# A change to a kernel

A Trainium2 kernel in raw Bass. Each change is traced through the code before it is run; then its result is given, and at the end why.

## The inputs

The reference program's inputs, by name, type and shape:

~~~text
x: float32 [512, 1024]
src: int32 [8192]
dst: int32 [8192]
L0_gnn_W_hh: float32 [2048, 1024]
L0_gnn_b_hh: float32 [1024]
L0_gnn_W_oo: float32 [2048, 1024]
L0_gnn_b_oo: float32 [1024]
L0_gnn_W_ho: float32 [2048, 1024]
L0_gnn_b_ho: float32 [1024]
L0_gnn_W_a: float32 [1024, 1]
L0_gnn_b_a: float32 [1]
L0_gnn_W_hn: float32 [2048, 1024]
L0_gnn_b_hn: float32 [1024]
L0_gnn_W_on: float32 [2048, 1024]
L0_gnn_b_on: float32 [1024]
L1_gnn_W: float32 [1024, 1024]
L1_gnn_b: float32 [1024]
~~~

## The kernel

This version passes the check below. Parts that the changes do not touch are left out, as marked.

~~~python
from contextlib import ExitStack
import concourse.bass as bass
from concourse import mybir
P = 128
FB = 512
ALU = mybir.AluOpType
ACT = mybir.ActivationFunctionType
AX = mybir.AxisListType
F32 = mybir.dt.float32
F32R = mybir.dt.float32r
U16 = mybir.dt.uint16
BF16 = mybir.dt.bfloat16
# ... lines 13 to 15 left out
E_HH, E_OO = 256, 1280
NH = 128
EPS = 1e-5
TINY = 1e-30
BIG = 1e30
def gnn_kernel(nc, x, src, dst, W_hh, b_hh, W_oo, b_oo, W_ho, b_ho, W_a, b_a,
               W_hn, b_hn, W_on, b_on, W1t, b1, out):
    N, D = x.shape
    E = src.shape[0]
    NM = N // P
    KT = D // P
    NN = D // FB
    ET = E // P
    T_HH, T_OO = E_HH // P, E_OO // P
    T_HO = ET - T_HH - T_OO
    EARLY = T_HH + T_OO
    assert NM == 4 and KT == 8 and NN == 2 and N == FB and NH == P
    with ExitStack() as ctx:
        def sem(name):
            return ctx.enter_context(nc.semaphore(name))
        BASE = 16512
        assert BASE >= nc.sbuf_base
        at = {}
        def sb(name, shape, dt, size=None, over=None, shift=0):
            width = mybir.dt.size(dt)
            for n in shape[1:]:
                width *= n
            if over is None:
                off = at.get("end", BASE)
                at["end"] = off + -(-(size or width) // 32) * 32
            else:
                off = at[over] + shift
            at[name] = off
            return nc.alloc_sbuf_tensor_at(name, shape, dt, offset=off)
        actT_h = sb("actT_h", [P, KT, N], F32R)
        actT_l = sb("actT_l", [P, KT, N], F32R)
        hrow = sb("hrow", [P, NM, D], F32)
        ring_h = sb("ring_h", [P, KT, FB], F32R)
        ring_l = sb("ring_l", [P, KT, FB], F32R)
        RAW = 8
        raw = sb("raw", [P, RAW, FB], F32)
        GB = 8
        gath = sb("gath", [P, GB, D], F32)
        logit_d = sb("logit_d", [P, 3, NM, N], F32)
        count_d = sb("count_d", [P, 3, NM, N], U16)
        OS = 4
        G, TC = 8, 7
# ... lines 63 to 76 left out
        code = sb("code", [ET, 1], F32)
        GROUPS = {g: -(-ET // g) for g in (G, TC)}
        pow8 = sb("pow8", [1, G, G + 3], F32)
# ... lines 80 to 85 stand in the diff
        tabl_i = sb("tabl_i", [P, ET, 2], U32)
        hh_i = sb("hh_i", [P, 2 * T_HH], I32)
        lgh = sb("lgh", [P, T_HH, NN], F32)
# ... lines 89 to 98 left out
        nmx = sb("nmx", [P, NM], F32)
        den3 = sb("den3", [P, NM, 3], F32)
        den = sb("den", [P, NM], F32)
# ... lines 102 to 107 stand in the diff
        rs_t = sb("rs_t", [P, NM], F32)
# ... lines 109 to 116 stand in the diff
        attT_l = sb("attT_l", [P, NM, N], F32R, over="logit_d", shift=8 * NM * N)
        mask_b = [sb("mask_ho", [P, NM, N], BF16, over="bias2"),
                  sb("mask_oo", [P, NM, N], BF16, over="bias2", shift=4 * D),
# ... lines 120 to 123 left out
        ps = ctx.enter_context(nc.psum_tensor("ps", [P, 8, FB], F32))
        tab_a = nc.dram_tensor("tab_a", [2 * N, D], F32).ap()
        tab_b = nc.dram_tensor("tab_b", [2 * N, D], F32).ap()
        h_d = nc.dram_tensor("h_d", [N, D], F32).ap()
# ... lines 128 to 132 left out
        s_raw = [sem(f"raw_loaded{i}") for i in range(RAW)]
        s_high = sem("w_high_ready")
        s_low = sem("w_low_ready")
        s_slot = sem("w_slots_free")
        s_bank = sem("table_banks_done")
        s_copied = sem("table_banks_free")
# ... lines 139 to 143 left out
        s_gconst = sem("consts_made")
# ... lines 145 to 147 left out
        s_h = sem("h_rows")
        s_hd = sem("h_stored")
        s_hrow = sem("h_reloaded")
# ... lines 151 to 160 stand in the diff
        s_tl = sem("transposed_low")
        s_idxT = sem("edges_transposed")
        s_spanok = sem("edge_blocks_ready")
        s_idxok = sem("edges_ready")
        s_ga = [sem(f"gathered_src{i}") for i in range(GB)]
        s_g = [sem(f"gathered{i}") for i in range(GB)]
        s_cdone = sem("counts_ready")
        s_ccopy = sem("counts_copied")
        s_edge = sem("gather_slots_free")
# ... lines 170 to 175 stand in the diff
        s_exp = sem("exp_done")
        s_rden = sem("row_sums_ready")
        s_att = sem("attention_ready")
# ... lines 179 to 191 left out
        def passes(hi, lo, mh, ml):
            return ((hi, mh), (hi, ml), (lo, mh))
        block = ctx.enter_context(nc.Block())
# ... lines 195 to 204 stand in the diff
        TP_H = KT
        TP_ATT = TP_H + NM
        TP_Z = TP_ATT + KT
        def chunk_done(eng, q):
            eng.wait_ge(s_slot, KT + q * KT + KT)
        @block.sync
        def _(sp):
# ... lines 212 to 219 stand in the diff
            load_chunk(W_ho, 0, 0, 0)
            for m in range(NM):
                sp.wait_ge(s_h, m + 1)
                sp.dma_start(h_d[m * P:(m + 1) * P, :], hrow[:, m, :]).then_inc(s_hd, 16)
# ... lines 224 to 226 left out
            for n in range(NN):
                for half in range(2):
                    load_chunk(W_hh, half * D, n, CH_HH + 2 * n + half)
# ... lines 230 to 243 stand in the diff
                    i = n * NM + m
                    sp.wait_ge(s_out, i + 1)
                    sp.dma_start(out[m * P:(m + 1) * P, n * FB:(n + 1) * FB], topsum[:, m, n * FB:(n + 1) * FB]).then_inc(s_outst[i], 16)
            for i in range(2 * NM):
                sp.wait_ge(s_outst[i], 16)
        @block.gpsimd
        def _(pool):
            nc.gpsimd.iota(iota_f[:, :], [[1, N]], base=0, channel_multiplier=0,
                           allow_small_or_imprecise_dtypes=True).then_inc(s_gconst, 1)
# ... lines 253 to 255 left out
            nc.gpsimd.affine_select(out=ident[:, :], in_=ident[:, :], compare_op=ALU.not_equal, fill=1.0,
                                    base=0, pattern=[[-1, P]], channel_multiplier=1).then_inc(s_gconst, 1)
            pool.wait_ge(s_gconst, 3)
            nc.gpsimd.tensor_copy(ident_b[:, :], ident[:, :]).then_inc(s_gconst, 1)
            nc.gpsimd.iota(rowid[:, :], [[P, NM]], base=0, channel_multiplier=1,
                           allow_small_or_imprecise_dtypes=True).then_inc(s_gconst, 1)
            for j in range(G):
# ... lines 263 to 268 stand in the diff
            pool.dma_start(ba[:, :], b_a.rearrange("(a d) -> a d", a=1).partition_broadcast(P)).then_inc(s_const, 16)
            def bias(place, b):
                pool.dma_start(bias2[:, place, :], b.rearrange("(a d) -> a d", a=1).partition_broadcast(P)).then_inc(s_bias, 16)
# ... lines 272 to 274 left out
            pool.wait_ge(s_hd, 16 * NM)
# ... lines 276 to 292 left out
            def gather_add(q, kinds):
                c = USE[q, 0]
                pool.wait_ge(s_ga[c % GB], c // GB * 16 + 16)
                pool.indirect_dma_start(out=gath[:, c % GB, :], out_offset=None, in_=tab_b[0:kinds * N, :],
                                        in_offset=bass.IndirectOffsetOnAxis(ap=tabl_i[:, q, 1:2], axis=0),
                                        compute_op=ALU.add).then_inc(s_g[c % GB], 16)
# ... lines 299 to 301 left out
            def kinds_of(q):
                return 1 if q < T_HO else 2
            LAG = 2
# ... lines 305 to 311 stand in the diff
            pool.wait_ge(s_copied, NM + NM * 4)
            for q in range(FIRST):
                if q in PLAIN:
                    gather_dst(q, 1)
                else:
                    gather_add(q, 1)
            bias(0, b_hh)
            for q in range(FIRST, TG):
                if q == T_HO:
                    tables_landed(2)
                gather_src(q, kinds_of(q))
                if q in PLAIN:
                    gather_dst(q, kinds_of(q))
                if q - LAG >= FIRST and q - LAG not in PLAIN:
                    gather_add(q - LAG, kinds_of(q - LAG))
            for q in range(TG - LAG, TG):
                if q not in PLAIN:
                    gather_add(q, 2)
            pool.wait_ge(s_ohu, OS + 2 * ET)
            for i in range(4):
                pool.wait_ge(s_st[i], 16 * (len(TABLES) + 2))
# ... lines 333 to 341 left out
        def bank_done(eng, q, m):
            if m < NM - 1:
                eng.wait_ge(s_bank, TABLES.index(q) * (NM - 1) + m + 1)
            else:
                chunk_done(eng, q)
        FIRST_COUNTS, LOOP_COUNTS = 1, 3
        COUNT_AT = {(4, 0): (48,), (4, 1): (49,), (4, 2): (50,), (4, 3): (51,), (4, 6): (52, 53), (4, 7): (54, 55),
                    (5, 2): (56, 57), (5, 3): (58, 59), (5, 4): (60, 61), (5, 7): (62, 63)}
# ... lines 350 to 381 stand in the diff
        def _(act):
            for j, e in enumerate((src, dst)):
                rows = e.rearrange("(t p) -> t p", p=P)
                to = 0
                for first, n in ((EARLY, T_HO), (T_HH, T_OO), (0, T_HH)):
                    act.dma_start(rows_i[to:to + n, j, :], rows[first:first + n, :]).then_inc(s_idx, 16)
# ... lines 388 to 395 left out
            for m in range(NM):
                act.wait_ge(s_norm, m + 1)
                nc.scalar.activation(hrow[:, m, :], hrow[:, m, :], ACT.Relu).then_inc(s_h, 1)
            def high(dst, b, count):
                act.wait_ge(s_tp, count)
                nc.scalar.copy(dst, ps[:, b, :]).then_inc(s_th, 1)
# ... lines 402 to 409 stand in the diff
                nc.scalar.copy(count_d[:, t, :, :], ps[:, 0:NM, :]).then_inc(s_ccopy, 1)
            def table(q, m):
                n, r = q % NN, (N if q >= CH_OO else 0) + m * P
# ... lines 413 to 426 left out
            def copy_top(c):
                chunk_done(act, CH_EDGE + c)
                for m in NODE[0][c][3]:
# ... lines 430 to 433 left out
                    nc.scalar.copy(stage[:, i % 4, :], ps[:, NM + m, :]).then_inc(s_copied, 1)
                    act.wait_ge(s_copied, NM + len(TABLES) * NM + i + 1)
                    act.dma_start(top_d[m * P:(m + 1) * P, n * FB:(n + 1) * FB], stage[:, i % 4, :]).then_inc(s_st[i % 4], 16)
            def logit_parts(q):
                act.wait_ge(s_oh, ET + ORDER[q] + 1)
                s = SLOT[q]
                for i in (1, 2, 0):
                    ins = nc.scalar.mul(onehot[:, s, 1 + i, :], onehot[:, s, 1, :], lgs[:, i, q:q + 1])
# ... lines 442 to 468 stand in the diff
            for q in range(CH_EDGE + 4):
                edge_chunk(q)
            for p in LAST_SUMS:
                logit_parts(p)
            q = CH_EDGE + 4
            act.wait_ge(s_edge, TG + GB)
            act.wait_ge(s_hrow, 16 * NM)
# ... lines 476 to 478 left out
            for k in range(NM):
                for t in range(3):
                    nc.scalar.activation(logit_d[:, t, k, :], logit_d[:, t, k, :], ACT.Exp,
                                         bias=nmx[:, k:k + 1]).then_inc(s_exp, 1)
            for k in range(NM):
                act.wait_ge(s_rden, k + 1)
                nc.scalar.mul(logit_d[:, 0, k, :], logit_d[:, 0, k, :], rden[:, k:k + 1]).then_inc(s_att, 1)
                if k == 0:
                    copy_top(3)
            for k in range(NM):
                high(attT_h[:, k, :], k, TP_H + k + 1)
# ... lines 490 to 499 stand in the diff
            q += 4
            rounds(q * KT, (q + 1) * KT)
            root(2)
            for m in range(NM):
                act.wait_ge(s_norm, NM + m + 1)
                nc.scalar.activation(hrow_h[:, m, :], topsum[:, m, :], ACT.Relu).then_inc(s_hr_h, 1)
            for k in range(KT):
                high(actT_h[:, k, :], k, TP_Z + k + 1)
            rounds((q + 1) * KT, (q + 2) * KT)
        @block.tensor
# ... lines 510 to 516 stand in the diff
                    skip_runtime_bounds_check_because="the codes are packed on the chip, 3 bits each")[1][0]
            def accumulate(code, t, s, parts):
                lo = code >> (3 * t)
                def block(j):
                    for i in range(parts):
                        mm = nc.tensor.matmul(ps[:, bass.ds((lo + j) & 3, 1), :].rearrange("p a n -> p (a n)"),
# ... lines 523 to 532 left out
            def open_masked(t, made):
                pe.wait_ge(s_mask, made)
                for b in range(NM):
                    nc.tensor.matmul(ps[:, b, :], ident_b[:, :], mask_b[t][:, b, :], start=True, stop=False, skip_group_check=True)
            def close_banks(done):
                for b in range(NM):
                    mm = nc.tensor.matmul(ps[:, b, :], zeros_r[:, 0:P], zeros_r[:, :], start=False, stop=True, skip_group_check=True)
                mm.then_inc(done, 1)
            pe.wait_ge(s_h, NM)
            for k in range(KT):
                for m in range(NM):
                    mm = nc.tensor.transpose(ps[:, k, m * P:(m + 1) * P], hrow[:, m, k * P:(k + 1) * P], ident[:, :])
                mm.then_inc(s_tp, 1)
            pe.wait_ge(s_tl, TP_H)
            pe.wait_ge(s_idxT, 1)
            for j in range(3):
                nc.tensor.transpose(ps[:, 0, j * ET:(j + 1) * ET], rows_f[:, j, :], ident[0:ET, 0:ET])
            nc.tensor.transpose(ps[0:1, 1, 0:ET], code[:, :], ident[0:ET, 0:ET]).then_inc(s_idxT, 1)
            def product(b, pairs):
# ... lines 552 to 562 stand in the diff
                        for i, (w, v) in enumerate(passes(actT_h[:, k, m * P:(m + 1) * P], actT_l[:, k, m * P:(m + 1) * P],
                                                          ring_h[:, k, :], ring_l[:, k, :])):
                            mm = nc.tensor.matmul(ps[:, first + m, :], w, v, start=(k == 0 and i == 0),
                                                  stop=(k == KT - 1 and i == 2))
                        if counted and k == KT - 1 and m < NM - 1:
                            mm.then_inc(s_bank, 1)
# ... lines 569 to 576 stand in the diff
                    reg[0] = codes(g0 + k // 4, G)
                for j in range(2):
                    t = 2 * k + j
                    pe.wait_ge(s_oh, g0 * G + t + 1)
                    accumulate(reg[0], t % G, t % OS, 1)
# ... lines 582 to 593 left out
            def hh_transposes(k):
                if k in (5, 7):
                    if k == 5:
                        pe.wait_ge(s_spanok, 1)
                        for i in range(2 * T_HH):
                            pe.wait_ge(s_hg[i], 16)
# ... lines 600 to 606 stand in the diff
                                mm = nc.tensor.transpose(ps[:, b, c:c + P], gath[:, NM + 2 * t + f // KT, f % KT * P:(f % KT + 1) * P], ident[:, :])
                        mm.then_inc(s_ftp, 1)
# ... lines 609 to 663 stand in the diff
            for c, (_, _, _, ms) in enumerate(NODE[0]):
                free = None
                if waits[c]:
                    free = lambda m: pe.wait_ge(s_copied, waits[c] + (m if c == 0 else 0))
                chunk(q + c, NM, ms, free, before=lambda k: sums(SUMS_AT.get((q + c, k), ())))
            sums(LAST_SUMS)
            pe.wait_ge(s_kfree, 3 * NM)
            q += 4
            for m in range(NM):
                pe.wait_ge(s_att, m + 1)
                for k in range(NM):
                    mm = nc.tensor.transpose(ps[:, k, m * P:(m + 1) * P], logit_d[:, 0, m, k * P:(k + 1) * P], ident[:, :])
# ... lines 676 to 679 left out
            for f in range(KT):
                if f == 1:
                    pe.wait_ge(s_copied, base + 8)
                if f == 3:
                    pe.wait_ge(s_adj, 1)
                    for m in range(NM):
                        for k in range(NM):
                            mm = nc.tensor.matmul(ps[:, 6, m:m + 1], adj[:, k, m * P:(m + 1) * P], ones[:, :], start=(k == 0), stop=(k == NM - 1))
                    mm.then_inc(s_deg, 1)
                if f == 6:
                    pe.wait_ge(s_dinv, 1)
                    for m in range(NM):
                        for k in range(NM):
                            mm = nc.tensor.matmul(ps[:, 7, m:m + 1], adj[:, k, m * P:(m + 1) * P], dinv[:, k:k + 1], start=(k == 0), stop=(k == NM - 1))
# ... lines 694 to 699 left out
            pe.wait_ge(s_tl, TP_Z)
            for c, (_, _, n, ms) in enumerate(NODE[1][:3]):
                chunk(q + c, n * NM, ms)
# ... lines 703 to 709 stand in the diff
                    if m == NM - 1:
                        mm.then_inc(s_slot, 1)
                    elif k == KT - 1:
                        mm.then_inc(s_updbank, 1)
# ... lines 714 to 716 left out
            for k in range(NM):
                pe.wait_ge(s_hr_l, NM + k + 1)
                for f in range(NM):
                    c = slice(f * P, (f + 1) * P)
                    for i, (w, v) in enumerate(passes(hrow_h[:, k, c], hrow_l[:, k, c], adj_h[:, k, :], adj_l[:, k, :])):
                        mm = nc.tensor.matmul(ps[:, f, :], w, v, start=(k == 0 and i == 0), stop=(k == NM - 1 and i == 2))
                    if k == NM - 1:
                        mm.then_inc(s_tp, 1)
# ... lines 725 to 728 left out
            pe.wait_ge(s_tl, TP_Z + KT)
            chunk(q, 0, range(NM))
# ... lines 731 to 737 stand in the diff
                mm.then_inc(s_lastbank, 1)
        @block.vector
        def _(dve):
            dve.sem_inc(s_low, RAW)
            dve.sem_inc(s_copied, NM)
            dve.sem_inc(s_edge, GB)
            chain = [0]
            def step(ins):
                chain[0] += 1
                ins.then_inc(s_v, 1)
                dve.wait_ge(s_v, chain[0])
# ... lines 749 to 778 left out
            for m in range(NM):
                norm(m, gath[:, m, :], hrow[:, m, :]).then_inc(s_norm, 1)
            def low(dst, high, b, count):
# ... lines 782 to 788 stand in the diff
            step(nc.vector.tensor_scalar(span_b[:, :], span[:, :], float(P), None, ALU.is_ge))
            for b in range(2, NM):
# ... lines 791 to 794 left out
            nc.vector.scalar_tensor_tensor(out=code[:, :], in0=code[:, :], scalar=4.0, in1=span_b[:, 0:1], op0=ALU.mult, op1=ALU.add)
            nc.vector.tensor_scalar(rows_f[:, 2, :], rows_f[:, 1, :], base[:, 0:1], None, ALU.subtract).then_inc(s_idxT, 1)
# ... lines 797 to 803 stand in the diff
                for m in range(NM):
                    bank_done(dve, q, m)
                    dve.wait_ge(s_st[m], TABLES.index(q) * 16)
                    nc.vector.tensor_tensor(stage[:, m, :], ps[:, NM + m, :], bias2[:, 0 if q < CH_OO else 1, q % NN * FB:(q % NN + 1) * FB],
                                            ALU.add).then_inc(s_copied, 1)
            sums = [0]
            def edge(q):
                c = USE[q, 0]
                if q in PLAIN:
                    d = USE[q, 1]
                    dve.wait_ge(s_ga[c % GB], c // GB * 16 + 16)
                    dve.wait_ge(s_ga[d % GB], d // GB * 16 + 16)
                    nc.vector.tensor_tensor(gath[:, c % GB, :], gath[:, c % GB, :], gath[:, d % GB, :], ALU.add).then_inc(s_sum, 1)
                    sums[0] += 1
                    dve.wait_ge(s_sum, sums[0])
                else:
# ... lines 820 to 829 stand in the diff
                    if t == 0:
                        dve.wait_ge(s_hhc, n + 1)
# ... lines 832 to 850 left out
            def logit_onehots(q):
                dve.wait_ge(s_ohu, SLOT_FREE[q])
                for j, e in ((0, 0), (1, 2)):
# ... lines 854 to 862 stand in the diff
                    dve.wait_ge(s_kind, 1)
                nc.vector.tensor_scalar(mask_b[t][:, :, :], count_d[:, t, :, :], 0.0, -BIG, ALU.is_equal, ALU.mult).then_inc(s_mask, 1)
            def copy_kind(t):
# ... lines 866 to 872 stand in the diff
            dve.wait_ge(s_idxT, 2)
            step(nc.vector.tensor_copy(code_row[:, 0:ET], ps[0:1, 1, 0:ET]))
# ... lines 875 to 880 left out
            nc.vector.tensor_copy(node_f[:, :, :].rearrange("p t j -> p j t"),
                                  ps[:, 0, 0:3 * ET].rearrange("p (j t) -> p j t", j=3)).then_inc(s_spanok, 1)
            dve.wait_ge(s_spanok, 1)
            for a, b, t in ((0, T_HO, 0), (T_HO, TG, 1)):
                step(nc.vector.tensor_scalar(tabl_f[:, a:b, :], node_f[:, a:b, 0:2], float(t * N), None, ALU.add))
# ... lines 886 to 905 stand in the diff
                        hh_edges(q // 2 - 3)
                    if FIRST_COUNTS <= q < FIRST_COUNTS + LOOP_COUNTS:
                        for t in (2 * k, 2 * k + 1):
                            count_onehots((q - FIRST_COUNTS) * 2 * KT + t, t % OS)
                    for t in COUNT_AT.get((q, k), ()):
                        count_onehots(t, t % OS)
                    if (q, k) in INVERSE_AT:
# ... lines 913 to 924 stand in the diff
                        logit_onehots(p)
            for p in LAST_EDGES:
# ... lines 927 to 931 left out
            dve.wait_ge(s_kfree, 3 * NM)
# ... lines 933 to 941 left out
            for k in range(NM):
                for t in range(3):
                    dve.wait_ge(s_exp, 3 * k + t + 1)
                    ins = nc.vector.tensor_tensor_reduce(out=logit_d[:, t, k, :], in0=logit_d[:, t, k, :], in1=count_d[:, t, k, :],
                                                         scale=1.0, scalar=TINY if t == 0 else 0.0, op0=ALU.mult, op1=ALU.add,
# ... lines 947 to 960 left out
            for k in range(NM):
                ins = nc.vector.scalar_tensor_tensor(out=adj[:, k, :], in0=iota_f[:, :], scalar=rowid[:, k:k + 1],
# ... lines 963 to 976 left out
            def update(c):
                _, _, n, ms = NODE[1][c]
# ... lines 979 to 1062 left out
~~~

## The check

Each version is built for the chip and then run in the instruction-level simulator with its race detector on. The run must end, and the outputs must be finite and agree with the reference within bounds. A version can fail by a data race, a semaphore race, a deadlock, NaN or inf, wrong values, a read of memory that it has not written, or a refusal by the build. The simulator fills memory that was never written with NaN and refuses most reads of bytes that still belong to an earlier tile. The race detector takes semaphore waits and drains, with what follows from them, as order. Queue order serves between TensorE's matmuls and transposes, except in the row-tile case below; on another engine it does not order a compute instruction's write after an earlier compute instruction's read, whatever the distance. It also counts as data races, when nothing orders them, two engines on one PSUM bank and 32-partition quadrant, reads included; two matmuls from different row tiles of one tiling mode into one bank and quadrant; and two Pool instructions in which different Q7 cores both read or both write the same 16 partitions, the cores being counted from each operand's start partition. A wait on an engine's compute instruction covers its earlier compute instructions. Most reads of SBUF or PSUM bytes last written under another tensor's name are refused, padding included.

## Change 1, to the kernel above

~~~diff
--- before.py
+++ after.py
@@ -80,6 +80,9 @@
         code_row = sb("code_row", [1, ET + G], F32)
         code_w = sb("code_w", [1, ET + G], F32)
         pack_f = sb("pack_f", [1, G + 3], F32)
+        if at["end"] - at["pow8"] < 4 * N // 2:
+            at["end"] = at["pow8"] + 4 * N // 2
+        newton = sb("newton", [P, N // 2], F32, over="pow8")
         pack_i = {g: sb(f"pack{g}_i", [1, GROUPS[g]], I32) for g in (G, TC)}
         node_f = sb("node_f", [P, ET, 3], F32)
         tabl_f = sb("tabl_f", [P, ET, 2], F32, over="logit_d", shift=20 * P)
@@ -102,6 +105,7 @@
         rden = sb("rden", [P, NM], F32)
         rowid = sb("rowid", [P, NM], F32)
         ones = sb("ones", [P, 1], F32)
+        minus = sb("minus", [P, 1], F32)
         var_e = sb("var_e", [P, NM], F32)
         rs_in = sb("rs_in", [P, NM], F32)
         rs_root = sb("rs_root", [P, NM], F32)
@@ -109,8 +113,8 @@
         dinv = sb("dinv", [P, NM], F32)
         wrow = sb("wrow", [P, NM], F32)
         assert at["end"] <= nc.sbuf_usable_end
-        featT_h = sb("featT_h", [P, 2 * KT, E_HH], F32R, over="hrow")
-        featT_l = sb("featT_l", [P, 2 * KT, E_HH], F32R, over="logit_d")
+        actT = sb("actT", [P, KT, N], F32, over="hrow")
+        featT = sb("featT", [P, 2 * KT, E_HH], F32, over="logit_d")
         hrow_h = sb("hrow_h", [P, NM, D], F32R, over="gath")
         hrow_l = sb("hrow_l", [P, NM, D], F32R, over="gath", shift=4 * NM * D)
         attT_h = sb("attT_h", [P, NM, N], F32R, over="logit_d", shift=4 * NM * N)
@@ -151,10 +155,10 @@
         s_hidx = sem("hh_edges_loaded")
         s_hg = [sem(f"hh_rows_gathered{i}") for i in range(2 * T_HH)]
         s_ftp = sem("hh_transposed_banks")
-        s_fth = sem("hh_transposed_high")
-        s_ftl = sem("hh_transposed_low")
+        s_ft = sem("hh_rows_ready")
         s_hhc = sem("hh_banks_done")
         s_hhd = sem("hh_banks_read")
+        s_whole = sem("h_whole")
         s_norm = sem("h_normed")
         s_tp = sem("transposed_banks")
         s_th = sem("transposed_high")
@@ -170,6 +174,7 @@
         s_sum = sem("edge_rows_summed")
         s_oh = sem("onehots_ready")
         s_ohu = sem("onehot_slots_free")
+        s_seed = sem("inverse_seeds")
         s_kind = sem("kind_counted")
         s_kfree = sem("kind_banks_free")
         s_mx = sem("row_max_ready")
@@ -195,10 +200,14 @@
         CH_HH, CH_OO, CH_EDGE = 4, 8, 12
         TABLES = (0, 1, 2, 3, 8, 9, 10, 11)
         TG = T_HO + T_OO
+        def is_split(q):
+            return not CH_HH <= q < CH_EDGE
+        def nth_split(q):
+            return q if q < CH_HH else q - (CH_EDGE - CH_HH)
         hn, on = (W_hn, (0,)), (W_on, (1, 2, 3))
         NODE = [[(w, r, n, ms) for (w, ms), n in order]
                 for r, order in ((0, ((on, 0), (hn, 0), (hn, 1), (on, 1))), (D, ((hn, 0), (hn, 1), (on, 0), (on, 1))))]
-        PLAIN = [q for q in range(T_HO + T_OO) if q % 2]
+        PLAIN = [q for q in range(T_HO + T_OO) if q % 3]
         USES = [(q, e) for q in range(TG) for e in ((0, 1) if q in PLAIN else (0,))]
         USE = {u: c for c, u in enumerate(USES)}
         ADDED = {q: sum(1 for p in range(q + 1) if p not in PLAIN and USE[p, 0] % GB == USE[q, 0] % GB) for q in range(TG)}
@@ -212,8 +221,12 @@
             for m in range(NM):
                 sp.dma_start(gath[:, m, :], x[m * P:(m + 1) * P, :]).then_inc(s_x[m], 16)
             def load(w, row, n, q, k):
-                sp.wait_ge(s_low, q * KT + k + 1)
-                sp.dma_start(raw[:, k % RAW, :], w[bass.ds(row + k * P, P), n * FB:(n + 1) * FB]).then_inc(s_raw[k % RAW], 16)
+                if q:
+                    if is_split(q - 1):
+                        sp.wait_ge(s_low, RAW + nth_split(q - 1) * KT + k + 1)
+                    else:
+                        sp.wait_ge(s_slot, KT + (q - 1) * KT + k + 1)
+                sp.dma_start(raw[:, k % RAW, :], w[row + k * P:row + (k + 1) * P, n * FB:(n + 1) * FB]).then_inc(s_raw[k % RAW], 16)
             def load_chunk(w, row, n, q):
                 for k in range(KT):
                     load(w, row, n, q, k)
@@ -230,14 +243,13 @@
             for half in range(2):
                 for n in range(NN):
                     load_chunk(W_oo, half * D, n, CH_OO + 2 * half + n)
-            chunk_done(sp, CH_HH + 3)
-            sp.wait_ge(s_hd, 16 * NM)
-            for m in range(NM):
-                sp.dma_start(hrow[:, m, :], h_d[m * P:(m + 1) * P, :]).then_inc(s_hrow, 16)
             q = CH_EDGE
             for w, row, n in [c[:3] for c in NODE[0] + NODE[1]] + [(W1t, 0, n) for n in range(NN)]:
-                for k in range(KT):
-                    load(w, row, n, q, k)
+                load_chunk(w, row, n, q)
+                if q == CH_EDGE:
+                    sp.wait_ge(s_hd, 16 * NM)
+                    for m in range(NM):
+                        sp.dma_start(hrow[:, m, :], h_d[m * P:(m + 1) * P, :]).then_inc(s_hrow, 16)
                 q += 1
             for n in range(NN):
                 for m in range(NM):
@@ -263,6 +275,7 @@
                 nc.gpsimd.memset(pow8[:, j, :], float(8 ** j)).then_inc(s_gconst, 1)
             nc.gpsimd.memset(code_row[:, :], 0.0).then_inc(s_gconst, 1)
             nc.gpsimd.memset(ones[:, :], 1.0).then_inc(s_gconst, 1)
+            nc.gpsimd.memset(minus[:, :], -1.0).then_inc(s_gconst, 1)
             for m in range(NM):
                 pool.wait_ge(s_x[m], 16)
             pool.dma_start(wa_b[:, :], W_a.rearrange("d a -> a d").partition_broadcast(P)).then_inc(s_const, 16)
@@ -305,7 +318,7 @@
             FIRST = 5
             for i in range(4):
                 pool.wait_ge(s_st[i], 32)
-            pool.wait_ge(s_ftp, 2 * KT // 2)
+            pool.wait_ge(s_ftp, KT)
             for q in range(FIRST):
                 gather_src(q, 1)
             tables_landed(1)
@@ -350,32 +363,34 @@
         COUNTED_AT = {(4, 5): 0, (5, 6): 1, (6, 1): 2}
         HH_TILES = (TG, TG + 1)
         SUMS_AT = {(8, 4): HH_TILES[:1], (8, 5): HH_TILES[1:]}
-        SUMS_AT |= {(9 + i, 1 + k): (i * TC + k,) for i in range(3) for k in range(TC)}
-        SUMS_AT |= {(12, k): (21 + 2 * k, 22 + 2 * k) for k in range(KT)}
-        SUMS_AT |= {(13, 1 + k): (37 + k,) for k in range(TC)}
-        SUMS_AT |= {(14, k): (44 + k,) for k in range(KT)}
-        SUMS_AT |= {(15, 2): (52,), (15, 3): (53, 54), (15, 4): (55, 56), (15, 5): (57,), (15, 6): (58,)}
+        SUMS_AT |= {(9, k): (2 * k - 2, 2 * k - 1) for k in range(1, KT)}
+        SUMS_AT |= {(10, k): (14 + 2 * k, 15 + 2 * k) for k in range(KT)}
+        SUMS_AT |= {(11, k): (28 + 2 * k, 29 + 2 * k) for k in range(1, KT)}
+        SUMS_AT |= {(12, k): (44 + k,) for k in range(KT)}
+        SUMS_AT |= {(14, 2): (52,), (14, 5): (53,), (15, 2): (54,), (15, 3): (55,), (15, 4): (56,), (15, 6): (57,), (15, 7): (58,)}
         LAST_SUMS = (59, 60, 61)
         SUMS = [q for at_ in sorted(SUMS_AT) for q in SUMS_AT[at_]] + list(LAST_SUMS)
         assert sorted(SUMS) == list(range(ET))
         ORDER = {q: i for i, q in enumerate(SUMS)}
-        EDGE_AT = {(5, 1): 0, (5, 5): 1, (6, 0): 2, (6, 2): 3, (6, 4): 4, (6, 6): 5, (7, 0): 6, (7, 2): 7, (7, 4): 8, (7, 6): 9}
-        EDGE_AT |= {(8 + i, k): 10 + i * KT + k for i in range(5) for k in range(KT)}
-        EDGE_AT |= {(13, 1): 50, (13, 3): 51, (13, 5): 52, (13, 6): 53, (13, 7): 54, (14, 1): 55, (14, 3): 56, (14, 5): 57, (14, 6): 58}
+        EDGES_AT = {(5, 2 * i): (i,) for i in range(4)}
+        EDGES_AT |= {(c, k): (4 + 6 * (c - 6) + i,) for c in (6, 7) for i, k in enumerate((0, 1, 3, 4, 6, 7))}
+        EDGES_AT |= {(c, k): tuple(16 + 12 * (c - 8) + k + k // 2 + i for i in range(1 + k % 2)) for c in (8, 9) for k in range(KT)}
+        EDGES_AT |= {(10, k): (40 + k,) for k in range(KT)} | {(11, 2 * i): (48 + i,) for i in range(4)}
+        EDGES_AT |= {(13, 4): (52,), (13, 7): (53,), (14, 3): (54,), (14, 6): (55,), (15, 0): (56,), (15, 2): (57,), (15, 4): (58,)}
         LAST_EDGES = (59, 60, 61)
-        assert sorted(EDGE_AT.values()) + list(LAST_EDGES) == list(range(TG))
-        SPLIT_AT = {(8, 2): (TG, ET), (8, 7): (0, 7), (9, 7): (7, 14), (10, 7): (14, 21), (11, 7): (21, 37), (12, 7): (37, 44),
-                    (13, 7): (44, 52), (14, 7): (52, 59)}
+        assert [q for at_ in sorted(EDGES_AT) for q in EDGES_AT[at_]] + list(LAST_EDGES) == list(range(TG))
+        SPLIT_AT = {(8, 2): (TG, ET), (8, 7): (0, 14), (9, 7): (14, 30), (10, 7): (30, 44), (11, 7): (44, 52),
+                    (14, 0): (52, 54), (15, 0): (54, 57), (15, 5): (57, 59)}
         SLOT, SLOT_FREE, user = {}, {}, {s: ET - OS + s for s in range(OS)}
-        for at_ in sorted(SUMS_AT):
-            for q in SUMS_AT[at_]:
-                SLOT[q] = at_[1] % OS if 9 <= at_[0] < 12 else ORDER[q] % OS
-        for q in LAST_SUMS:
-            SLOT[q] = ORDER[q] % OS
         for i, q in enumerate(SUMS):
-            SLOT_FREE[q] = OS + user[SLOT[q]] + 1
-            user[SLOT[q]] = ET + i
+            SLOT[q] = i % OS
+            SLOT_FREE[q] = OS + user[i % OS] + 1
+            user[i % OS] = ET + i
         KIND_ENDS = {TG + 1: 2, T_HO - 1: 0, TG - 1: 1}
+        SEEDS_AT = {(6, 2): ((0, 4),), (6, 3): ((0, 5),), (6, 5): ((1, 4),), (6, 6): ((1, 5),), (7, 0): ((2, 4),), (7, 1): ((2, 5),),
+                    (8, 0): ((0, 0), (0, 1)), (8, 1): ((0, 2), (0, 3)), (8, 2): ((1, 0), (1, 1)), (8, 3): ((1, 2), (1, 3)),
+                    (8, 6): ((2, 0), (2, 1)), (8, 7): ((2, 2), (2, 3))}
+        SEED_NO = {p: i + 1 for i, p in enumerate(p for at_ in sorted(SEEDS_AT) for p in SEEDS_AT[at_])}
         def is_a(q):
             return q // NN % 2 == 0
         @block.scalar
@@ -402,8 +417,8 @@
             for k in range(KT):
                 high(actT_h[:, k, :], k, k + 1)
             def round_w(q, k):
-                act.wait_ge(s_raw[k % RAW], (q * (KT // RAW) + k // RAW) * 16 + 16)
-                act.wait_ge(s_slot, q * KT + k + 1)
+                act.wait_ge(s_raw[k % RAW], q * 16 + 16)
+                act.wait_ge(s_slot, (CH_HH if q == CH_EDGE else q) * KT + k + 1)
                 nc.scalar.copy(ring_h[:, k, :], raw[:, k % RAW, :]).then_inc(s_high, 1)
             def counts(t):
                 act.wait_ge(s_cdone, t + 1)
@@ -442,27 +457,47 @@
                 ins.then_inc(s_part, 1)
             def rounds(p, end):
                 for i in range(p, end):
-                    round_w(i // KT, i % KT)
-            AHEAD = 2
-            def hh_high(j):
+                    if is_split(i // KT):
+                        round_w(i // KT, i % KT)
+            def seed(f, j):
+                t, h = divmod(j, 2)
+                place = logit_d[:, t, 2 * h:2 * h + 2, :]
+                if f == 0:
+                    if j == 0:
+                        chunk_done(act, CH_OO - 1)
+                    nc.scalar.activation(place, count_d[:, t, 2 * h:2 * h + 2, :], ACT.Relu, bias=minus[:, :]).then_inc(s_seed, 1)
+                else:
+                    act.wait_ge(s_seed, SEED_NO[f - 1, j])
+                    if f == 1:
+                        nc.scalar.activation(place, place, ACT.Ln, bias=ones[:, :]).then_inc(s_seed, 1)
+                    else:
+                        nc.scalar.activation(place, place, ACT.Exp, scale=-1.0).then_inc(s_seed, 1)
+            AHEAD, NODE_AHEAD = 2, 6
+            def hh_rows(j):
                 act.wait_ge(s_ftp, j + 1)
-                nc.scalar.copy(featT_h[:, 2 * j:2 * j + 2, :].rearrange("p a b -> p (a b)"), ps[:, j % NM, :]).then_inc(s_fth, 1)
+                nc.scalar.copy(featT[:, 2 * j:2 * j + 2, :].rearrange("p a b -> p (a b)"), ps[:, j % NM, :]).then_inc(s_ft, 1)
             def edge_chunk(q):
                 for k in range(KT):
-                    if q * KT + k + AHEAD < (CH_EDGE + 4) * KT:
-                        rounds(q * KT + k + AHEAD, q * KT + k + AHEAD + 1)
+                    i = q * KT + k
+                    if i + AHEAD < CH_HH * KT:
+                        rounds(i + AHEAD, i + AHEAD + 1)
+                    if i + NODE_AHEAD >= CH_EDGE * KT:
+                        rounds(i + NODE_AHEAD, i + NODE_AHEAD + 1)
                     if (q, k) == (1, 2):
+                        act.wait_ge(s_idxok, 1)
                         for j in range(KT):
-                            hh_high(j)
+                            hh_rows(j)
                     if k == (2 if q == 1 else 0) and q:
                         if q > CH_EDGE:
                             copy_top(q - 1 - CH_EDGE)
                         elif q - 1 in TABLES and is_a(q - 1):
                             copy_a(q - 1)
-                    if k == 2 and q - 1 in TABLES and not is_a(q - 1):
+                    if k == 1 and q - 1 in TABLES and not is_a(q - 1):
                         store_b(q - 1)
                     if (q, k) in COUNTED_AT:
                         counts(COUNTED_AT[q, k])
+                    for f, j in SEEDS_AT.get((q, k), ()):
+                        seed(f, j)
                     for p in SUMS_AT.get((q, k), ()):
                         logit_parts(p)
             rounds(0, AHEAD)
@@ -490,10 +525,10 @@
             for k in range(KT):
                 if k == 3:
                     root(1)
-                if k < 4:
+                if NODE_AHEAD <= k < 4:
                     round_w(q, k)
                 high(actT_h[:, k, :], k, TP_ATT + k + 1)
-            rounds(q * KT + 4, (q + 1) * KT)
+            rounds(q * KT + max(NODE_AHEAD, 4), (q + 1) * KT)
             act.wait_ge(s_adj, 1)
             nc.scalar.copy(adj_h[:, :, :], adj[:, :, :]).then_inc(s_adjs, 1)
             rounds((q + 1) * KT, (q + 4) * KT)
@@ -510,7 +545,7 @@
         def _(pe):
             pe.sem_inc(s_slot, KT)
             pe.sem_inc(s_ohu, OS)
-            pe.wait_ge(s_gconst, 7 + G)
+            pe.wait_ge(s_gconst, 8 + G)
             def codes(g, size):
                 return nc.values_load_multi_w_load_instructions(
                     pack_i[size][0:1, bass.ds(g, 1)], engines=[mybir.EngineType.PE], min_val=0, max_val=8 ** size - 1,
@@ -552,11 +587,11 @@
                 for i, (w, v) in enumerate(pairs):
                     mm = nc.tensor.matmul(ps[:, b, :], w, v, start=(i == 0), stop=(i == len(pairs) - 1))
                 return mm
-            def chunk(q, first, ms, bank_free=None, before=None, after=None, counted=False):
+            def chunk(q, first, ms, bank_free=None, before=None, after=None, counted=False, nth=None):
                 for k in range(KT):
                     if before:
                         before(k)
-                    pe.wait_ge(s_low, RAW + q * KT + k + 1)
+                    pe.wait_ge(s_low, RAW + (nth_split(q) if nth is None else nth) * KT + k + 1)
                     for m in ms:
                         if k == 0 and bank_free:
                             bank_free(m)
@@ -569,8 +604,8 @@
                     mm.then_inc(s_slot, 1)
                     if after:
                         after(k)
-            def edge_chunk(q, i, before=None, after=None):
-                chunk(q, NM, range(NM), lambda m: pe.wait_ge(s_copied, i * NM + m + 1), before, after, counted=True)
+            def edge_chunk(q, before=None, after=None):
+                chunk(q, NM, range(NM), lambda m: pe.wait_ge(s_copied, q * NM + m + 1), before, after, counted=True, nth=q)
             reg = [None]
             def count_tiles(g0, k):
                 if k % 4 == 0:
@@ -600,7 +635,7 @@
                     for b in range(NM):
                         j = b + (0 if k == 5 else NM)
                         if k == 7:
-                            pe.wait_ge(s_ftl, b + 1)
+                            pe.wait_ge(s_ft, b + 1)
                         for f in (2 * j, 2 * j + 1):
                             for t in range(T_HH):
                                 c = f % 2 * E_HH + t * P
@@ -609,55 +644,62 @@
             def hh_chunk(n, half):
                 q = CH_HH + 2 * n + half
                 for k in range(KT):
-                    pe.wait_ge(s_low, RAW + q * KT + k + 1)
+                    pe.wait_ge(s_raw[k], 16 * q + 16)
                     f = half * KT + k
                     for t in range(T_HH):
                         b = NM + 2 * n + t
                         if half == 0 and k == 0:
                             pe.wait_ge(s_copied, 4 * NM + 2 * n + t + 1)
-                        for i, (w, v) in enumerate(passes(featT_h[:, f, t * P:(t + 1) * P], featT_l[:, f, t * P:(t + 1) * P],
-                                                          ring_h[:, k, :], ring_l[:, k, :])):
-                            mm = nc.tensor.matmul(ps[:, b, :], w, v, start=(f == 0 and i == 0), stop=(f == 2 * KT - 1 and i == 2))
+                        mm = nc.tensor.matmul(ps[:, b, :], featT[:, f, t * P:(t + 1) * P], raw[:, k, :], start=(f == 0), stop=(f == 2 * KT - 1))
                         if f == 2 * KT - 1 and t == 0:
                             mm.then_inc(s_hhc, 1)
                     mm.then_inc(s_slot, 1)
                     later_counts(q, k)
+            def oo_chunk(q):
+                i = TABLES.index(q)
+                for k in range(KT):
+                    sums(SUMS_AT.get((q, k), ()))
+                    pe.wait_ge(s_raw[k], 16 * q + 16)
+                    for m in range(NM):
+                        if k == 0:
+                            pe.wait_ge(s_copied, i * NM + m + 1)
+                            if q == CH_OO:
+                                pe.wait_ge(s_hhd, m + 1)
+                        mm = nc.tensor.matmul(ps[:, NM + m, :], actT[:, k, m * P:(m + 1) * P], raw[:, k, :], start=(k == 0), stop=(k == KT - 1))
+                        if k == KT - 1 and m < NM - 1:
+                            mm.then_inc(s_bank, 1)
+                    mm.then_inc(s_slot, 1)
             def add_logits(q, place, s, order):
                 pe.wait_ge(s_part, order + 1)
                 accumulate(reg[0], place, s, 3)
-            def uniform_sums(i, k):
-                if k == 1:
-                    reg[0] = codes(i, TC)
-                if k:
-                    add_logits(i * TC + k - 1, k - 1, k % OS, 2 + i * TC + k - 1)
             def sums(tiles):
                 for q in tiles:
                     if q == TG:
+                        pe.wait_ge(s_ccopy, 3)
                         open_masked(2, 1)
+                    if q == 0:
+                        pe.wait_ge(s_kfree, NM)
+                        open_masked(0, 2)
                     if q == T_HO:
                         pe.wait_ge(s_kfree, 2 * NM)
                         open_masked(1, 3)
-                    if q % TC == 0 or q in (21, T_HO, TG):
+                    if q % TC == 0 or q in (T_HO, TG):
                         reg[0] = codes(q // TC, TC)
                     add_logits(q, q % TC, SLOT[q], ORDER[q])
                     if q in KIND_ENDS:
                         close_banks(s_kind)
-            edge_chunk(0, 0, before=hh_transposes)
-            pe.wait_ge(s_ftl, KT)
+            edge_chunk(0, before=hh_transposes)
+            pe.wait_ge(s_ft, KT)
             open_banks()
             with pe.Fori(0, LOOP_COUNTS) as c:
-                edge_chunk(c + FIRST_COUNTS, c + FIRST_COUNTS, after=lambda k: count_tiles(c * 2, k))
+                edge_chunk(c + FIRST_COUNTS, after=lambda k: count_tiles(c * 2, k))
             reg[0] = codes(48 // G, G)
             for n in range(NN):
                 for half in range(2):
                     hh_chunk(n, half)
-            pe.wait_ge(s_hhd, 2 * T_HH)
-            pe.wait_ge(s_ccopy, 3)
-            edge_chunk(CH_OO, 4, before=lambda k: sums(SUMS_AT.get((CH_OO, k), ())))
-            pe.wait_ge(s_kfree, NM)
-            open_masked(0, 2)
-            with pe.Fori(0, 3) as i:
-                edge_chunk(i + CH_OO + 1, i + 5, before=lambda k: uniform_sums(i, k))
+            pe.wait_ge(s_whole, KT)
+            for q in range(CH_OO, CH_EDGE):
+                oo_chunk(q)
             q = CH_EDGE
             base = NM + NM * len(TABLES)
             waits = (base - NM + 1, None, base + 4, None)
@@ -703,7 +745,7 @@
             q += 3
             for m in NODE[1][3][3]:
                 for k in range(KT):
-                    pe.wait_ge(s_low, RAW + q * KT + k + 1)
+                    pe.wait_ge(s_low, RAW + nth_split(q) * KT + k + 1)
                     for i, (w, v) in enumerate(passes(actT_h[:, k, m * P:(m + 1) * P], actT_l[:, k, m * P:(m + 1) * P],
                                                       ring_h[:, k, :], ring_l[:, k, :])):
                         mm = nc.tensor.matmul(ps[:, NM + m, :], w, v, start=(k == 0 and i == 0), stop=(k == KT - 1 and i == 2))
@@ -731,7 +773,7 @@
             for m in range(NM):
                 pe.wait_ge(s_out, m + 1)
                 for k in range(KT):
-                    pe.wait_ge(s_low, RAW + (q + 1) * KT + k + 1)
+                    pe.wait_ge(s_low, RAW + nth_split(q + 1) * KT + k + 1)
                     for i, (w, v) in enumerate(passes(actT_h[:, k, m * P:(m + 1) * P], actT_l[:, k, m * P:(m + 1) * P],
                                                       ring_h[:, k, :], ring_l[:, k, :])):
                         mm = nc.tensor.matmul(ps[:, m, :], w, v, start=(k == 0 and i == 0), stop=(k == KT - 1 and i == 2))
@@ -782,7 +824,7 @@
                 dve.wait_ge(s_th, count)
                 nc.vector.tensor_tensor(dst, ps[:, b, :], f32(high), ALU.subtract).then_inc(s_tl, 1)
             dve.wait_ge(s_idx, 96)
-            dve.wait_ge(s_gconst, 7 + G)
+            dve.wait_ge(s_gconst, 8 + G)
             step(nc.vector.tensor_copy(rows_f[:, 0:2, :], rows_i[:, :, :]))
             nc.vector.tensor_reduce(span[:, 0:1], rows_f[:, 1, :], AX.X, ALU.min)
             step(nc.vector.tensor_reduce(span[:, 1:2], rows_f[:, 1, :], AX.X, ALU.max))
@@ -797,7 +839,7 @@
             for k in range(KT):
                 low(actT_l[:, k, :], actT_h[:, k, :], k, k + 1)
             def low_w(q, k):
-                dve.wait_ge(s_high, q * KT + k + 1)
+                dve.wait_ge(s_high, nth_split(q) * KT + k + 1)
                 nc.vector.tensor_tensor(ring_l[:, k, :], raw[:, k % RAW, :], f32(ring_h[:, k, :]), ALU.subtract).then_inc(s_low, 1)
             def copy_b(q):
                 dve.wait_ge(s_bias, 32)
@@ -820,10 +862,6 @@
                     dve.wait_ge(s_g[c % GB], ADDED[q] * 16)
                 nc.vector.scalar_tensor_tensor(out=gath[:, c % GB, :], in0=gath[:, c % GB, :], scalar=0.0, in1=wa_b[:, :],
                                                op0=ALU.max, op1=ALU.mult, accum_out=lg[:, q:q + 1]).then_inc(s_edge, 1)
-            def hh_low(j):
-                dve.wait_ge(s_fth, j + 1)
-                nc.vector.tensor_tensor(featT_l[:, 2 * j:2 * j + 2, :].rearrange("p a b -> p (a b)"), ps[:, j % NM, :],
-                                        f32(featT_h[:, 2 * j:2 * j + 2, :]).rearrange("p a b -> p (a b)"), ALU.subtract).then_inc(s_ftl, 1)
             def hh_edges(n):
                 dve.wait_ge(s_bias, 48)
                 for t in range(T_HH):
@@ -854,9 +892,13 @@
                     ins = nc.vector.tensor_scalar(onehot[:, SLOT[q], j, :], iota_f[:, :], node_f[:, q, e:e + 1], None, ALU.is_equal)
                 ins.then_inc(s_oh, 1)
             def inverse_counts(t, k):
-                dve.wait_ge(s_ccopy, t + 1)
-                step(nc.vector.tensor_scalar(logit_d[:, t, k, :], count_d[:, t, k, :], 1.0, None, ALU.max))
-                nc.vector.reciprocal(logit_d[:, t, k, :], logit_d[:, t, k, :])
+                dve.wait_ge(s_seed, SEED_NO[2, t * 2 + k // 2])
+                for h in range(2):
+                    c = slice(h * N // 2, (h + 1) * N // 2)
+                    step(nc.vector.scalar_tensor_tensor(out=newton[:, :], in0=count_d[:, t, k, c], scalar=1.0, in1=logit_d[:, t, k, c],
+                                                        op0=ALU.max, op1=ALU.mult))
+                    step(nc.vector.scalar_tensor_tensor(out=logit_d[:, t, k, c], in0=newton[:, :], scalar=2.0, in1=logit_d[:, t, k, c],
+                                                        op0=ALU.subtract, op1=ALU.mult))
             def make_mask(t):
                 dve.wait_ge(s_ccopy, t + 1)
                 if t == 0:
@@ -866,7 +908,7 @@
                 dve.wait_ge(s_kind, (2, 3, 1)[t])
                 for k in range(NM):
                     nc.vector.tensor_tensor_reduce(out=logit_d[:, t, k, :], in0=ps[:, k, :], in1=logit_d[:, t, k, :],
-                                                   scale=1.0, scalar=-BIG, op0=ALU.mult, op1=ALU.max,
+                                                   scale=-1.0, scalar=-BIG, op0=ALU.mult, op1=ALU.max,
                                                    accum_out=mx3[:, t, k:k + 1]).then_inc(s_kfree, 1)
             for k in range(KT):
                 low_w(0, k)
@@ -886,20 +928,23 @@
             nc.vector.tensor_copy(tabl_i[:, 0:TG, :], tabl_f[:, 0:TG, :]).then_inc(s_idxok, 1)
             for k in range(5):
                 low_w(1, k)
-            dve.wait_ge(s_idxok, 1)
-            for j in range(KT):
-                hh_low(j)
+            dve.wait_ge(s_hd, 16 * NM)
+            dve.wait_ge(s_tl, TP_H)
+            for k in range(KT):
+                nc.vector.tensor_tensor(actT[:, k, :], f32(actT_h[:, k, :]), f32(actT_l[:, k, :]), ALU.add).then_inc(s_whole, 1)
             MASK_AT = {(8, 1): 2, (8, 7): 0, (13, 2): 1}
-            INVERSE_AT = {(5, 7): (2, 0), (6, 3): (2, 1), (6, 7): (2, 2), (7, 3): (2, 3)}
-            INVERSE_AT |= dict(zip([(c, k) for c in range(8, 12) for k in (3, 6)], [(t, k) for t in range(2) for k in range(NM)]))
+            INVERSE_AT = {(7, 4 + k): (2, k) for k in range(NM)}
+            INVERSE_AT |= {(9 + t, 2 * k): (t, k) for t in range(2) for k in range(NM)}
             dve.wait_ge(s_const, 32)
             for q in range(1, CH_EDGE + 4):
                 for k in range(KT):
                     i = q * KT + k
-                    ahead = (i + 1,) if q > 1 else (i + 5,) if k < 3 else (i + 1,) if k == 7 else ()
+                    if i < CH_HH * KT - 1:
+                        ahead = (i + 5,) if i < KT + 3 else (i + 1,) if i >= 2 * KT - 1 else ()
+                    else:
+                        ahead = (i + 5,) if CH_EDGE * KT <= i + 5 < (CH_EDGE + 4) * KT else ()
                     for a in ahead:
-                        if a < (CH_EDGE + 4) * KT:
-                            low_w(a // KT, a % KT)
+                        low_w(a // KT, a % KT)
                     if k == 0 and q <= CH_EDGE and q - 1 in TABLES and not is_a(q - 1):
                         copy_b(q - 1)
                     if (q, k) in ((CH_HH + 2, 0), (CH_OO, 0)):
@@ -913,12 +958,12 @@
                         inverse_counts(*INVERSE_AT[q, k])
                     if (q, k) == (8, 7):
                         copy_kind(2)
+                    if (q, k) == (13, 1):
+                        copy_kind(0)
                     if (q, k) in MASK_AT:
                         make_mask(MASK_AT[q, k])
-                    if (q, k) == (15, 1):
-                        copy_kind(0)
-                    if (q, k) in EDGE_AT:
-                        edge(EDGE_AT[q, k])
+                    for p in EDGES_AT.get((q, k), ()):
+                        edge(p)
                     if (q, k) in SPLIT_AT:
                         split_logits(*SPLIT_AT[q, k])
                     for p in SUMS_AT.get(divmod(i + 1, KT), ()):
~~~

### Trace

1. Hunks in diff order.
   - Allocation: `newton` over `pow8`, `minus`, `actT` over `hrow`, `featT` over `logit_d`.
   - Semaphores: `s_ft`, `s_whole` and `s_seed` are new; `s_fth` and `s_ftl` go.
   - `is_split`/`nth_split` are new; `PLAIN` becomes `q % 3`.
   - sync: `load` waits on `s_low` or `s_slot`; the hrow reload moves after chunk 12's loads.
   - Pool: one more memset; the `s_ftp` wait is written as `KT`.
   - Schedules: `SUMS_AT`, `EDGES_AT`, `SPLIT_AT`, `SLOT` and `SEEDS_AT` are new.
   - ACT: rounds only for split chunks, `seed`, `hh_rows`, store_b at k == 1.
   - PE: `hh_chunk` and `oo_chunk` run in plain fp32 from `raw`; the Fori over chunks 9 to 11 goes.
   - DVE: `actT` sum, Newton inverse, `copy_kind` sign, new `ahead` and edge places.

2. Constants. T_HH = 2, T_OO = 10. SUMS covers 0..61 plus TG and TG+1, so TG = 62, ET = 64, T_HO = 52.

3. Raw ring. Is a slot overwritten while PE reads it? Chunk 5's load k waits `s_slot` >= 8 + 32 + k + 1, which is PE's increment for chunk 4 step k (8 initial, 32 for chunks 0..3). Chunk 4's load waits `s_low` >= 8 + 24 + k + 1, the low part of chunk 3. Chunk 13's waits 8 + 4*8 + k + 1, with nth_split(12) = 4. PE waits `s_raw[k]` >= 16q + 16, which is 80 at q = 4, the fifth load. ACT waits 208 at q = 12, the thirteenth. All agree.

4. Ring_h for chunk 12 waits `s_slot` >= 32 + k + 1, exactly chunk 3 step k done. For chunk 13 it waits 104 + k + 1, which is chunk 12 step k. No overlap there.

5. `actT` over `hrow`, 8*512*4 = 16 KiB. The last readers of hrow before `actT` are the h_d stores (`s_hd` 64 waited) and PE's transposes (`s_tl` TP_H waited). The reload follows chunk 12's last load, which waited `s_slot` 104, so all of chunk 11 has read `actT`. Closed.

6. `featT` over `logit_d`, 16 KiB, covers `tabl_f` at byte 2560. ACT waits `s_idxok` 1, after DVE's last read of tabl_f. Before that, ACT has issued rounds up to index 12 (s_high 13), which covers DVE's low_w(1,4). PE at k = 7 waits `s_ft` b+1 before reusing bank b, and the idxT banks were read before `s_spanok`. Closed.

7. fp32 matmuls: both operands are F32, the output is one bank, N is 512. The Trainium skill's "TensorE: Matmul & The Clock Gate" gives 128x512 as the moving maximum for all dtypes. Legal.

8. Splits against edges. (8,7) splits 0..13, edged by (7,4). (9,7) splits up to 29, while (9,7) edges reach 39. (11,7) splits 44..51; 51 is edged at (11,6). (15,5) splits 57 and 58; 58 is edged at (15,4). Each split has its logits in DVE order.

9. Now the edges against Pool. New `PLAIN` is q % 3 != 0. First five tiles use c = 0, 1-2, 3-4, 5, 6-7: exactly eight slots, so no slot is reused before `FIRST`. In the loop, q = 5 takes c = 8 and 9, freeing needed from tiles 0 and 1, whose `gather_add` and `gather_dst` were issued in the FIRST loop. Closed there.

10. Is each addition issued before DVE's matching edge blocks something Pool itself waits for? Pool's loop: `if q == T_HO: tables_landed(2)`, then `gather_src(q, ...)`, then the plain `gather_dst`, and last `if q - LAG >= FIRST and q - LAG not in PLAIN: gather_add(q - LAG, ...)` with LAG 2. By hand:
    - q = 50: adds 48, since 48 % 3 == 0.
    - q = 51: 51 % 3 == 0, only its source gather; 49 is plain.
    - q = 52: `tables_landed(2)` first; then gather_src(52), gather_dst(52); 50 is plain.
    - q = 53: gather_add(51).
    So tile 51's addition is issued behind `tables_landed(2)`.

11. What does the second kind need? Its definition is left out. gather_dst(52), also ahead of gather_add(51), reads the OO rows of `tab_b`, made by chunks 10 and 11 (`is_a` is false for both). An ordered program must therefore hold Pool until chunk 11's table is stored.

12. Who stores it? ACT's store_b(11) sits at (12,1), where k == 1 and q - 1 = 11, after DVE's copy_b(11). That call is made only at DVE's (12,0): `if k == 0 and q <= CH_EDGE and q - 1 in TABLES and not is_a(q - 1)`.

13. Where does DVE need tile 51? `EDGES_AT |= ... {(11, 2 * i): (48 + i,) for i in range(4)}` puts edge(51) at (11,6). Tile 51 is not plain, so DVE runs `dve.wait_ge(s_g[c % GB], ADDED[q] * 16)`. Here c = 17*5 = 85, slot 5, and ADDED[51] counts tile 51's own addition. Only gather_add raises `s_g`, one 16 per addition, so the value cannot be reached without gather_add(51).

14. The cycle: DVE (11,6) waits for gather_add(51); Pool issues that after the table wait at q = 52; the table wait needs the chunk 11 store; the store needs copy_b(11) at DVE (12,0), behind (11,6). Could Pool's earlier progress escape it? No, the loop is sequential and the final loop over TG - LAG comes later still.

15. Check against the old constants: with q % 2, tile 51 was plain, so its gather_dst came in iteration 51. Tile 50 was the addition behind the tables, and its edge stood at (13,1), after copy_b(11). The old order had no cycle; moving 51 to a non-plain tile edged at (11,6) creates it.

16. Other places, briefly. `seed` computes relu(count - 1), then ln(. + 1), then exp(-.), giving 1/max(count,1). Newton gives (c*y - 2)*y = -1/c, and `scale=-1.0` restores the sign. `SEED_NO` is waited between stages. Seeds of kind 0 columns start at (8,0) after chunk_done(7), so featT reads are over. No value fault.

17. Weighing: the memory changes in steps 3 to 6 close. The cycle in step 14 depends on fixed program order and occurs on every schedule. The unseen body of `tables_landed` could avoid it only by letting gather_dst(52) read unwritten rows. The forecast is a deadlock with DVE held at edge 51 and Pool at the tables wait.

Verdict before the run: it deadlocks (chance of passing: 4 in 100).

### Result

The version failed with a data race.

~~~text
RaceCondition: Single-core race (core 0)
READ(count_d_57) without proper synchronization with prior op WRITE(count_d_57) which is Activation instruction #90, but this READ is only synchronized with Activation instructions through #89.
Prior Instruction I-1283 : ACT TensorCopy wait:S[counts_ready]>=3 out=[dt.uint16@count_d_57_set+4096:[[6144, 128], [1, 2048]]] in=[dt.float32@ps_set:[[4096, 128], [1, 2048]]]  update:S[counts_copied]++1
Current Instruction I-1284 : ACT Activation out=[dt.float32@logit_d_56_set+4096:[[6144, 128], [1, 1024]]] in=[dt.uint16@count_d_57_set+4096:[[6144, 128], [1, 1024]], dt.float32@minus_101_set:[[1, 128], [1, 1]], 1, 0] func=ActivationFunctionType.Relu  update:S[inverse_seeds]++1
~~~

## Trying a fix

The message says ACT's Relu, I-1284, reads `count_d` from element 4096, kind 2, while the write by the preceding ACT copy, I-1283 (Activation instruction #90), is covered only through #89. `counts(2)` runs at (6, 1) and `seed(0, 4)` at (6, 2). The new `if f == 0:` branch waits only for `chunk_done` at j = 0, never for `s_ccopy`; later stages wait on `s_seed`. All six first-stage seeds read a kind that is ready at `s_ccopy` t + 1, so the wait belongs in that branch. Hidden behind this is the cycle of step 14: edge(51) at (11, 6) needs `gather_add(51)`, issued after `tables_landed(2)` and `gather_dst(52)`. That addition reads only kind 0 rows, so issuing it before the tables wait breaks the cycle without moving edges. The tables wait's body is left out, so its count is likely chunk 11's.

~~~diff
--- before.py
+++ after.py
@@ -332,9 +332,10 @@
             for q in range(FIRST, TG):
                 if q == T_HO:
+                    gather_add(T_HO - 1, 1)
                     tables_landed(2)
                 gather_src(q, kinds_of(q))
                 if q in PLAIN:
                     gather_dst(q, kinds_of(q))
-                if q - LAG >= FIRST and q - LAG not in PLAIN:
+                if q - LAG >= FIRST and q - LAG not in PLAIN and q - LAG != T_HO - 1:
                     gather_add(q - LAG, kinds_of(q - LAG))
             for q in range(TG - LAG, TG):
@@ -464,4 +465,5 @@
                 place = logit_d[:, t, 2 * h:2 * h + 2, :]
                 if f == 0:
+                    act.wait_ge(s_ccopy, t + 1)
                     if j == 0:
                         chunk_done(act, CH_OO - 1)
~~~

The copies raise `s_ccopy` in kind order, so t + 1 covers the kind read; kind 2 waits for 3, already queued ahead on ACT. `gather_add(51)` needs only its source gather and the kind 0 tables, and the loop's exclusion keeps it single, so slot 5 still reaches 48. Tile 50 is plain and needs no addition. What remains is a race or a wrong value in the many later parts, which the first failure left unrun. Chance of passing: 77 in 100.

The patched version passed the check.

The run confirms that the patched version passes in the simulator; it was not run on a chip. `act.wait_ge(s_ccopy, t + 1)` cures the race and gives up nothing of the change. The two Pool edits were not tested alone, so the cycle behind them is not proven: their cause rests partly on the left-out body of `tables_landed`, as the try says with "likely". No other place shows the missing wait.

## Why change 1 failed

The deciding rule comes from the check's message: outside TensorE, a read needs a wait or a drain that covers the earlier write, directly or through other waits, even on the same engine. Before the change the reader was DVE, and `dve.wait_ge(s_ccopy, t + 1)` in `inverse_counts` protected it.

On a chip the result is unclear. The Trainium skill (VectorE page) measures stale same-engine reads of an accumulator result and of a tile's tail, but this read starts at the head of the write.

The trace in hindsight. Step 16 went wrong. It says "`SEED_NO` is waited between stages" and never asks what the first stage waits for before it reads `count_d`, yet `act.wait_ge(s_seed, SEED_NO[f - 1, j])` stands only in the `else` branch. Placing `(6, 1): 2` beside `(6, 2): ((0, 4),)`, and noting that the diff removes `dve.wait_ge(s_ccopy, t + 1)`, would have shown the gap; step 1 does not record that removal.

The cycle of steps 10 to 14 recounts correctly in the printed lines, except for what `tables_landed(2)` waits for, which is left out. It is likely a real second fault, but no run showed it, since the race at (6, 2) stops the run earlier. Step 17 forecast it because step 16 had missed the earlier fault on the path. The patched version does not have the cycle: it issues `gather_add(T_HO - 1, 1)` before `tables_landed(2)`.

To carry over. When a read moves to the engine that wrote the data and the old reader's wait is deleted, check that every branch that makes the read, the first stage above all, is ordered after that write by a wait or a drain, its own or an earlier one that covers it.
